# A change to a kernel

A Trainium2 kernel in raw Bass. Each change is traced through the code before it is run; then its result is given, and at the end why.

## The inputs

The reference program's inputs, by name, type and shape:

~~~text
x: float32 [4, 2048, 512]
ctx_768: float32 [4, 77, 384]
L0_xattn_W_text: float32 [512, 512]
L0_xattn_b_text: float32 [512]
L0_xattn_W_audio: float32 [384, 512]
L0_xattn_b_audio: float32 [512]
L0_xattn_W_out: float32 [512, 512]
L0_xattn_b_out: float32 [512]
L0_xattn_g1: float32 [512]
L0_xattn_beta1: float32 [512]
L0_xattn_g2: float32 [512]
L0_xattn_beta2: float32 [512]
L0_xattn_g_out: float32 [512]
L0_xattn_beta_out: float32 [512]
~~~

## The kernel

This version passes the check below. Parts that the changes do not touch are left out, as marked.

~~~python
from contextlib import ExitStack
import concourse.bass as bass
from concourse import mybir
F32 = mybir.dt.float32
F32R = mybir.dt.float32r
ALU = mybir.AluOpType
ACT = mybir.ActivationFunctionType
AX_X = mybir.AxisListType.X
P = 128
EPS = 1e-5
def cross_attention(nc, x, ctx, w_text, b_text, w_audio, b_audio, w_out, b_out,
                    g1, beta1, g2, beta2, g_out, beta_out, out):
    B, L, D = x.shape
    _, S, DA = ctx.shape
    H = w_text.shape[1]
    KD, KA, KH = D // P, DA // P, H // P
    SCALE = float(H) ** -0.5
    assert D == H == 4 * P and DA % P == 0 and S < P
    T = 2
    ROWS = T * P
    STEPS = B * L // ROWS
    PER_BATCH = L // ROWS
    BS = B * S
    KEYS = [(at, min(P, BS - at)) for at in range(0, BS, P)]
# ... lines 25 to 29 left out
    LIN_B, SCORE_B, NX_B = SW - 1, 0, S
    LIN_A, SCORE_A, NX_A = 0, 1, S + 1
    WIDTH = [SW + D] + [D - k * P + SW for k in range(1, KD)]
    OFFSET = [sum(WIDTH[:k]) for k in range(KD)]
    Y_AT = [OFFSET[0] + SW] + OFFSET[1:]
    COLS = sum(WIDTH)
    FEAT_AT = [OFFSET[0]] + [OFFSET[k] + D - k * P for k in range(1, KD)]
    SCORE_AT = [FEAT_AT[0] + SCORE_B] + [FEAT_AT[k] + SCORE_A for k in range(1, KD)]
    LIN_AT = [FEAT_AT[0] + LIN_B] + [FEAT_AT[k] + LIN_A for k in range(1, KD)]
    NX_AT = [FEAT_AT[0] + NX_B] + [FEAT_AT[k] + NX_A for k in range(1, KD)]
    with ExitStack() as stack:
        def sb(name, shape, dt=F32):
            return stack.enter_context(nc.sbuf_tensor(name, shape, dt))
        def sem(name):
            return stack.enter_context(nc.semaphore(name))
        psT = stack.enter_context(nc.psum_tensor("psT", [P, 512], F32))
        psY = stack.enter_context(nc.psum_tensor("psY", [P, T, 1024], F32))
        psE = stack.enter_context(nc.psum_tensor("psE", [P, 512], F32))
        psO = stack.enter_context(nc.psum_tensor("psO", [P, 512], F32))
        psD = stack.enter_context(nc.psum_tensor("psD", [P, 512], F32))
        B_BANK = (psY[:, 0, 0:512], psY[:, 1, 0:512])
        A_BANK = (psY[:, 0, 512:1024], psY[:, 1, 512:1024])
# ... lines 52 to 59 stand in the diff
        gain = sb("gain", [P, H])
        shift = sb("shift", [P, H])
        neg_half = sb("neg_half", [P, 4])
        xs_rows = sb("xs", [P, B, T, X_ROW])
        xs = xs_rows[:, :, :, X_AT:X_AT + D]
        x_hi = sb("x_hi", [P, 2, T, D], F32R)
        x_lo = sb("x_lo", [P, 2, T, D], F32R)
# ... lines 67 to 81 left out
        waste_dve = sb("waste_dve", [P, 4, H + 32], mybir.dt.bfloat16)
        waste_act = sb("waste_act", [P, 2, H], mybir.dt.bfloat16)
        VECS = (g1, g2, beta2, b_audio, beta1, b_text)
        vec_rows = sb("vec_rows", [len(VECS) * KH, P])
        vec_cols = sb("vec_cols", [P, len(VECS) * KH])
        g1s = vec_cols[:, 0:KH]
        bt_rows = sb("bt_rows", [P, H])
        bo_rows = sb("bo_rows", [P, H])
        cd_cols = sb("cd_cols", [P, KH, 2])
# ... lines 91 to 97 stand in the diff
        vT = sb("vT", [P, KH, BS])
        vT_hi = sb("vT_hi", [P, KH, BS], F32R)
        vT_lo = sb("vT_lo", [P, KH, BS], F32R)
        kg_hi = sb("kg_hi", [P, KH, BS], F32R)
        kg_lo = sb("kg_lo", [P, KH, BS], F32R)
        wo_hi = sb("wo_hi", [P, KH, H], F32R)
        wo_lo = sb("wo_lo", [P, KH, H], F32R)
# ... lines 105 to 108 left out
        def borrow(where, n):
            used[where] += n
            assert used[where] <= room[where].shape[1]
            return room[where][:, used[where] - n:used[where]]
# ... lines 113 to 119 stand in the diff
        mean_r = kg_hi[:, 0, 0:P]
        ones = borrow(1, P)
        diag = borrow(1, BS)
        assert len(KEYS) <= KA
# ... lines 124 to 131 stand in the diff
        bt_loaded, bo_loaded = sem("bt_loaded"), sem("bo_loaded")
        gs_loaded, t_copied = sem("gs_loaded"), sem("t_copied")
        mean_r_ready = sem("mean_r_ready")
        ident_ready, ones_ready, gain_ready = sem("ident_ready"), sem("ones_ready"), sem("gain_ready")
        cxT_psum, cxT_ready = sem("cxT_psum"), sem("cxT_ready")
        vec_psum, vec_ready = sem("vec_psum"), sem("vec_ready")
        vT_psum, vT_ready, vT_hi_ready, vT_lo_ready = sem("vT_psum"), sem("vT_ready"), sem("vT_hi_ready"), sem("vT_lo_ready")
        wc_ready, wtT_psum = sem("wc_ready"), sem("wtT_psum")
        wtT_hi_ready, wtT_lo_ready, lin_ready = sem("wtT_hi_ready"), sem("wtT_lo_ready"), sem("lin_ready")
        bc_ready, cd_cols_ready, pick_ready = sem("bc_ready"), sem("cd_cols_ready"), sem("pick_ready")
        cd_rows_psum, cd_rows_ready = sem("cd_rows_psum"), sem("cd_rows_ready")
        g_psum, g_hi, g_lo = sem("g_psum"), sem("g_hi"), sem("g_lo")
        mean_psum, kc_ready, ksq_ready, kvar_psum = sem("mean_psum"), sem("kc_ready"), sem("ksq_ready"), sem("kvar_psum")
# ... lines 145 to 152 stand in the diff
        dve_own, pool_own, act_own = sem("dve_own"), sem("pool_own"), sem("act_own")
# ... lines 154 to 160 stand in the diff
        xT_psum, x_hi_ready, x_lo_ready = sem("xT_psum"), sem("x_hi_ready"), sem("x_lo_ready")
        projB_psum, proj_psum = sem("projB_psum"), sem("proj_psum")
        part_ready, sc_ready, quad_ready = sem("part_ready"), sem("sc_ready"), sem("quad_ready")
# ... lines 164 to 178 left out
        def pipeline(eng, body, first):
# ... lines 180 to 184 left out
            with eng.Fori(first, STEPS // B) as i:
                for b in range(B):
                    body(b, i, lambda lag: True)
            body(0, STEPS // B, lambda lag: lag > 0)
        assert T == 2 and B == 4
        def wait_if_positive(eng, s, per, i, const):
            value = per * B * i + const
            if isinstance(i, int) and value <= 0:
                return
            eng.wait_ge(s, value)
        block = stack.enter_context(nc.Block())
# ... lines 196 to 208 stand in the diff
                    if isinstance(i, int) and i == 0:
                        if b == 0:
                            sp.wait_ge(wtT_psum, KH)
                            sp.wait_ge(lin_ready, KD)
                        if b == 2:
                            for k in range(KD):
                                at, n = Y_AT[k], D - k * P
                                for buf, made in ((proj_hi, g_hi), (proj_lo, g_lo)):
                                    sp.wait_ge(made, k + 1)
                                    one = f32(buf[:, 0:1, at:at + n])
                                    sp.dma_start(f32(buf[:, 1:B, at:at + n]), one.to_broadcast([P, B - 1, n])).then_inc(t_copied, 16)
                            sp.wait_ge(wo_ready, KH)
                    for t in range(T):
                        wait_if_positive(sp, hid_ready, T, i, T * (b - B) + t + 1)
# ... lines 223 to 228 stand in the diff
                            for q in range(B):
                                lo, hi = max(q * S, at), min((q + 1) * S, at + w)
                                if lo < hi:
                                    sp.dma_start(f32(dst[lo - q * S:hi - q * S, q, :]), src[lo - at:hi - at, n, :]).then_inc(val_placed, 16)
                if live(6):
                    q, j = (b - 6) % B, i + (b - 6) // B
                    wait_if_positive(sp, out_ready, T, i, T * (b - 6) + T)
                    dst = out[q, bass.ds(j * ROWS, ROWS), :].rearrange("(p t) d -> p t d", t=T)
                    sp.dma_start(dst, zs[:, q, :, :]).then_inc(out_stored[q], 16)
# ... lines 238 to 255 left out
        def _(pool):
# ... lines 257 to 266 left out
            nc.gpsimd.memset(xs_rows[:, :, :, X_AT + D:X_AT + D + 1], 1.0).then_inc(extras_ready, 1)
            for buf in (proj_hi, proj_lo):
                for k in range(KD):
                    at = FEAT_AT[k]
                    nc.gpsimd.memset(f32(buf[:, :, at:at + SW]), 0.0).then_inc(pool_own, 1)
            pool.wait_ge(pool_own, 2 + 2 * KD)
            for k in range(KD):
                at = NX_AT[k]
                nc.gpsimd.memset(f32(proj_hi[:, :, at:at + 1]), -1.0 / D).then_inc(extras_ready, 1)
            for k in range(KH):
# ... lines 277 to 292 stand in the diff
            def gain_of(b, i, t, lag):
                q = (b - lag) % B
                wait_if_positive(pool, z_ready, T, i, T * (b - lag) + t + 1)
                nc.gpsimd.tensor_tensor(zs[:, q, t, :], zs[:, q, t, :], gain[:], ALU.mult).then_inc(zg_ready, 1)
            def shift_of(b, i, t, lag):
                q = (b - lag) % B
                wait_if_positive(pool, zg_ready, T, i, T * (b - lag) + t + 1)
                nc.gpsimd.tensor_tensor(zs[:, q, t, :], zs[:, q, t, :], shift[:], ALU.add).then_inc(out_ready, 1)
# ... lines 301 to 332 left out
            pool.wait_ge(z_ready, T * (LAST - 2) + 2)
            nc.gpsimd.tensor_tensor(zs[:, q, 1, :], zs[:, q, 1, :], gain[:], ALU.mult).then_inc(zg_ready, 1)
            pool.wait_ge(zg_ready, T * (LAST - 2) + 2)
# ... lines 336 to 375 stand in the diff
                    last = nc.scalar.activation(proj_hi[:, 0, at:at + n], W_BANK[k][:, skip:skip + n], ACT.Copy,
                                                scale=1.0 if skip == 0 else 2.0)
                last.then_inc(g_hi, 1)
# ... lines 379 to 391 stand in the diff
                                     bias=vec_cols[:, 2 * KH + k:2 * KH + k + 1]).then_inc(kT_ready, 1)
                if k >= 1:
                    act.wait_ge(kT_ready, k)
# ... lines 395 to 412 stand in the diff
                wait_if_positive(act, sq_ready, T, i, T * (b - 4) + t + 1)
                nc.scalar.activation(waste_act[:, t, :], hid[:, (b - 3) % 2, t, :], ACT.Square,
                                     bias=sc[:, q, t, S:S + 1],
                                     accum_out=stat[:, (b + 1) % B, T + t:T + t + 1]).then_inc(sq_ready, 1)
            def normalise(b, i, t):
# ... lines 418 to 420 left out
                if t == 0 and (not isinstance(stored, int) or stored > 0):
# ... lines 422 to 436 left out
            def body(b, i, live):
# ... lines 438 to 445 left out
                if live(0):
                    hi_part(b, i, 1)
                if live(2):
                    prob_round(b, i)
                if live(3):
# ... lines 451 to 458 stand in the diff
            nc.scalar.activation(GAIN_P, gain[:], ACT.Copy).then_inc(params_ready, 1)
            nc.scalar.activation(SHIFT_P, shift[:], ACT.Copy).then_inc(params_ready, 1)
            normalise(1, END, 0)
# ... lines 462 to 469 left out
            nc.scalar.activation(zs[:, q, 1, :], hid[:, (LAST - 1) % 2, 1, :], ACT.Identity, bias=shift2[:, q, 1:2],
                                 scale=rstd[:, q, T + 1:T + 2]).then_inc(z_ready, 1)
        @block.vector
        def _(dve):
            own = [0]
            def link(ins):
# ... lines 476 to 482 stand in the diff
                link(nc.vector.tensor_scalar(sums[:, k:k + 1], sums[:, 8 + k:9 + k], -1.0 / H, None, ALU.mult))
# ... lines 484 to 494 stand in the diff
            nc.vector.tensor_scalar(bt_rows[:], bt_rows[:], sums[:, 5:6], None, ALU.add).then_inc(bc_ready, 1)
# ... lines 496 to 525 stand in the diff
                    last = nc.vector.scalar_tensor_tensor(proj_lo[:, 0, at:at + n], W_BANK[k][:, skip:skip + n],
# ... lines 527 to 541 stand in the diff
            for n, (at, w) in enumerate(KEYS):
                last = nc.vector.tensor_scalar(kvar[0:w, n:n + 1], A_BANK[1][0:w, n:n + 1], EPS, None, ALU.add)
# ... lines 544 to 585 stand in the diff
                nc.vector.tensor_tensor(sc_part[:, t, :], psY[:, t, B_AT:B_AT + SC], score_c[:, q, :], ALU.add).then_inc(part_ready, 1)
            def scores_and_quad(b, i, t):
                q = (b - 1) % B
                wait_if_positive(dve, proj_psum, T, i, T * (b - 1) + t + 1)
                wait_if_positive(dve, part_ready, T, i, T * (b - 1) + t + 1)
                at = 512 + D - P + SCORE_A
                nc.vector.tensor_tensor(sc[:, q, t, :], psY[:, t, at:at + SC], sc_part[:, t, :], ALU.add).then_inc(sc_ready, 1)
                nc.vector.tensor_tensor_reduce(out=waste_dve[:, t, 0:QUAD_W], in0=psY[:, t, QUAD_AT:QUAD_AT + QUAD_W],
                                               in1=xs_rows[:, q, t, X_AT - 1:X_AT + D + 1], scale=1.0, scalar=sums[:, 6:7],
# ... lines 595 to 651 left out
            def gained(j, t):
# ... lines 653 to 656 left out
                nc.vector.scalar_tensor_tensor(zs[:, q, t, :], hid[:, j % 2, t, :], sc[:, q, t, S:S + 1], GAIN_P,
                                               ALU.add, ALU.mult).then_inc(gained_ready, 1)
            def scaled(j, t, roots, gains):
# ... lines 660 to 662 left out
                nc.vector.scalar_tensor_tensor(zs[:, q, t, :], zs[:, q, t, :], rstd[:, q, T + t:T + t + 1], SHIFT_P,
                                               ALU.mult, ALU.add).then_inc(out_tail, 1)
            def late_guard(j, at, w, squares):
# ... lines 666 to 678 stand in the diff
            residual(1, END, 0)
            shifted_logits(1, END)
            residual(1, END, 1)
# ... lines 682 to 694 left out
            scaled(LAST, 0, STEPS + 2, 3)
            scaled(LAST, 1, STEPS + 3, 4)
        @block.tensor
# ... lines 698 to 731 stand in the diff
                    last = nc.tensor.matmul(W_BANK[k][:, 0:D - k * P], a[:, h, k * P:(k + 1) * P], w[:, h, k * P:D],
                                            start=(n == 0), stop=(n == len(passes) - 1))
                last.then_inc(g_psum, 1)
            pe.wait_ge(wtT_lo_ready, KH)
            gram(0)
            pe.wait_ge(mean_r_ready, 1)
            pe.wait_ge(vT_hi_ready, KH)
            pe.wait_ge(vT_lo_ready, KH)
            passes = [(k, v) for v in (vT_hi, vT_lo) for k in range(KH)]
            for n, (k, v) in enumerate(passes):
                last = nc.tensor.matmul(A_BANK[0][:, 0:BS], mean_r, v[:, k, :], start=(n == 0), stop=(n == len(passes) - 1))
            last.then_inc(mean_psum, 1)
            pe.wait_ge(ones_ready, 2)
            for k in range(1, KD):
                gram(k)
            pe.wait_ge(ksqsum_ready, KH - 1)
# ... lines 748 to 800 stand in the diff
                wait_if_positive(pe, prob_lo_ready, 1, i, b - 2)
                for t in range(T):
                    last = nc.tensor.transpose(psE[0:S, t * P:(t + 1) * P], prob[:, b % 2, t, :], ident[:])
                last.then_inc(probT_psum, 1)
            def project(b, i, t, between=None):
                q, par = (b - 1) % B, (b - 1) % 2
                if isinstance(i, int) and (i, b, t) == (0, 2, 0):
# ... lines 808 to 818 stand in the diff
                    to = 512 + max(k - 1, 0) * P
                    last = nc.tensor.matmul(psY[:, t, to:to + n0], part[:, par, t, k * P:(k + 1) * P],
                                            w[:, q, at:at + n0], start=(n == 0), stop=(n == len(PASSES) - 1))
                last.then_inc(proj_psum, 1)
            def mix(b, i, t, lag, mixed=psO[:]):
                q = (b - lag) % B
                wait_if_positive(pe, prob_lo_ready, 1, i, b - lag + 1)
                if isinstance(i, int) and (i, b, t) == (0, 2, 0):
# ... lines 827 to 833 stand in the diff
                if live(0):
                    transpose_x(b, i, 0)
                if live(1):
# ... lines 837 to 843 left out
                if live(2):
                    mix(b, i, 0, 2)
            pipeline(pe, body, 1)
# ... lines 847 to 853 stand in the diff
_PRE = "L0_xattn_"
_INS = ["x", "ctx_768"] + [_PRE + n for n in ("W_text", "b_text", "W_audio", "b_audio", "W_out", "b_out",
                                              "g1", "beta1", "g2", "beta2", "g_out", "beta_out")]
# ... lines 857 to 872 left out
~~~

## The check

Each version is built for the chip and then run in the instruction-level simulator with its race detector on. The run must end, and the outputs must be finite and agree with the reference within bounds. A version can fail by a data race, a semaphore race, a deadlock, NaN or inf, wrong values, a read of memory that it has not written, or a refusal by the build. The simulator fills memory that was never written with NaN and refuses most reads of bytes that still belong to an earlier tile. The race detector takes semaphore waits and drains, with what follows from them, as order. Queue order serves between TensorE's matmuls and transposes, except in the row-tile case below; on another engine it does not order a compute instruction's write after an earlier compute instruction's read, whatever the distance. It also counts as data races, when nothing orders them, two engines on one PSUM bank and 32-partition quadrant, reads included; two matmuls from different row tiles of one tiling mode into one bank and quadrant; and two Pool instructions in which different Q7 cores both read or both write the same 16 partitions, the cores being counted from each operand's start partition. A wait on an engine's compute instruction covers its earlier compute instructions. Most reads of SBUF or PSUM bytes last written under another tensor's name are refused, padding included.

## Change 1, to the kernel above

~~~diff
--- before.py
+++ after.py
@@ -52,8 +52,8 @@
         ident = sb("ident", [P, P])
         proj_hi = sb("proj_hi", [P, B, COLS], F32R)
         proj_lo = sb("proj_lo", [P, B, COLS], F32R)
-        val_hi = sb("val_hi", [S, B, H], F32R)
-        val_lo = sb("val_lo", [S, B, H], F32R)
+        val_hi = sb("val_hi", [P, B, H], F32R)
+        val_lo = sb("val_lo", [P, B, H], F32R)
         score_c = sb("score_c", [P, B, SC])
         score_d = psD[:, 0:BS].rearrange("p (b s) -> p b s", b=B)
         floor = psD[:, BS:BS + 2 * T]
@@ -91,7 +91,7 @@
         cd_rows = sb("cd_rows", [2, BS])
         pick = sb("pick", [2, 2, P])
         sums = sb("sums", [P, 16])
-        osums = sb("osums", [P, KH + 1])
+        vmean = sb("vmean", [P, 2, len(KEYS)])
         lin = sb("lin", [P, KD])
         wa = sb("wa", [P, KA, H])
         cxT = sb("cxT", [P, KA, BS])
@@ -113,7 +113,7 @@
         values = borrow(0, B * H)
         vbuf = values[:, 0:len(KEYS) * H].rearrange("p (n h) -> p n h", n=len(KEYS))
         cx = values[:, 0:B * DA].rearrange("p (b d) -> p b d", b=B)[0:S]
-        kSq = borrow(0, KH * BS).rearrange("p (k n) -> p k n", k=KH)
+        kSq0 = borrow(0, BS)
         kSqSum = borrow(0, BS)
         kT = borrow(1, KH * BS).rearrange("p (k n) -> p k n", k=KH)
         mean_of = borrow(1, P)
@@ -124,8 +124,8 @@
         vb_hi = wa[:, 0:len(KEYS), :].bitcast(F32R)
         wt = xs_rows[:, 0:2, :, X_AT:X_AT + D].rearrange("p b t d -> p (b t) d")
         wo = xs_rows[:, 2:4, :, X_AT:X_AT + D].rearrange("p b t d -> p (b t) d")
-        wtT_hi = x_hi[:].rearrange("p c t d -> p (c t) d")
-        wtT_lo = x_lo[:].rearrange("p c t d -> p (c t) d")
+        assert KH * D == B * H
+        wtT_hi, wtT_lo = val_hi, val_lo
         wt_loaded = [sem(f"wt_loaded{k}") for k in range(KD)]
         wa_loaded, wo_loaded = sem("wa_loaded"), sem("wo_loaded")
         ctx_loaded, vec_loaded = sem("ctx_loaded"), sem("vec_loaded")
@@ -145,8 +145,8 @@
         ksqsum_ready, diag_ready, krows_psum = sem("ksqsum_ready"), sem("diag_ready"), sem("krows_psum")
         kvar_ready, krstd_ready, kn_ready, kT_ready = sem("kvar_ready"), sem("krstd_ready"), sem("kn_ready"), sem("kT_ready")
         kg_hi_ready, kg_lo_ready = sem("kg_hi_ready"), sem("kg_lo_ready")
-        osums_ready, wo_centred, wo_hi_ready = sem("osums_ready"), sem("wo_centred"), sem("wo_hi_ready")
-        wo_ready, bo_ready, val_placed = sem("wo_ready"), sem("bo_ready"), sem("val_placed")
+        wo_hi_ready, wo_ready, val_placed = sem("wo_hi_ready"), sem("wo_ready"), sem("val_placed")
+        vsum_ready, vmean_ready = sem("vsum_ready"), sem("vmean_ready")
         val_psum, val_ready, val_hi_ready, val_lo_ready = sem("val_psum"), sem("val_ready"), sem("val_hi_ready"), sem("val_lo_ready")
         m_psum, m_hi, m_lo, cd_psum, cd_ready = sem("m_psum"), sem("m_hi"), sem("m_lo"), sem("cd_psum"), sem("cd_ready")
         extras_ready, lin_hi_ready, lin_lo_ready = sem("extras_ready"), sem("lin_hi_ready"), sem("lin_lo_ready")
@@ -154,7 +154,8 @@
         W_BANK = (psT[:], B_BANK[0], psD[:], psO[:])
         V_BANK = (A_BANK[0], A_BANK[1], B_BANK[1], psE[:])
         VAL_BANK = (psT[:], B_BANK[0], A_BANK[1])
-        M_BANK = (psD[:], psO[:], A_BANK[0], A_BANK[1])
+        KSQ = (kSq0, A_BANK[1][:, 0:BS], B_BANK[1][:, 0:BS], psE[:, 0:BS])
+        M_BANK = (psO[:], B_BANK[0], A_BANK[0], A_BANK[1])
         C_BANK, D_BANK = psE[:], psD[:]
         x_loaded = [[sem(f"x_loaded{b}{t}") for t in range(T)] for b in range(B)]
         out_stored = [sem(f"out_stored{b}") for b in range(B)]
@@ -196,13 +197,12 @@
         @block.sync
         def _(sp):
             wt_rows = w_text.rearrange("(k p) h -> p k h", p=P)
-            for k in range(KD):
+            for k in range(2):
                 sp.dma_start(wt[:, k, :], wt_rows[:, k, :]).then_inc(wt_loaded[k], 16)
-                if k == 1:
-                    sp.dma_start(cx, ctx.rearrange("b s d -> s b d")).then_inc(ctx_loaded, 16)
+            sp.dma_start(cx, ctx.rearrange("b s d -> s b d")).then_inc(ctx_loaded, 16)
             sp.dma_start(wa[:], w_audio.rearrange("(k p) h -> p k h", p=P)).then_inc(wa_loaded, 16)
-            for n, v in enumerate(VECS):
-                sp.dma_start(vec_rows[n * KH:(n + 1) * KH, :], v.rearrange("(k p) -> k p", p=P)).then_inc(vec_loaded, 16)
+            for k in range(2, KD):
+                sp.dma_start(wt[:, k, :], wt_rows[:, k, :]).then_inc(wt_loaded[k], 16)
             sp.dma_start(wo, w_out.rearrange("(k p) h -> p k h", p=P)).then_inc(wo_loaded, 16)
             def body(b, i, live):
                 if live(0):
@@ -223,6 +223,7 @@
                         src = x[b, bass.ds(i * ROWS, ROWS), :].rearrange("(p t) d -> p t d", t=T)[:, t, :]
                         sp.dma_start(xs[:, b, t, :], src).then_inc(x_loaded[b][t], 16)
                 if isinstance(i, int) and (i, b) == (0, B - 1):
+                    sp.wait_ge(m_psum, KD)
                     for n, (at, w) in enumerate(KEYS):
                         for made, src, dst in ((val_hi_ready, f32(vb_hi), val_hi), (val_lo_ready, vbuf, val_lo)):
                             sp.wait_ge(made, n + 1)
@@ -277,16 +278,21 @@
                 pool.wait_ge(vT_ready, k + 1)
                 pool.wait_ge(vT_hi_ready, k + 1)
                 nc.gpsimd.tensor_tensor(vT_lo[:, k, :], vT[:, k, :], f32(vT_hi[:, k, :]), ALU.subtract).then_inc(vT_lo_ready, 1)
-                pool.wait_ge(osums_ready, k + 1)
-                nc.gpsimd.tensor_scalar(wo[:, k, :], wo[:, k, :], 1.0, osums[:, k:k + 1], ALU.mult, ALU.add).then_inc(wo_centred, 1)
-            for k in range(KH):
-                pool.wait_ge(wo_centred, k + 1)
+            for k in range(KH):
                 pool.wait_ge(wo_hi_ready, k + 1)
                 nc.gpsimd.tensor_tensor(wo_lo[:, k, :], wo[:, k, :], f32(wo_hi[:, k, :]), ALU.subtract).then_inc(wo_ready, 1)
-            pool.wait_ge(osums_ready, KH + 1)
-            nc.gpsimd.tensor_scalar(bo_rows[:], bo_rows[:], 1.0, osums[:, KH:KH + 1], ALU.mult, ALU.add).then_inc(bo_ready, 1)
             pool.wait_ge(kvar_ready, 1)
             nc.gpsimd.tensor_tensor(krstd[:, 0:3], kvar[:, 0:3], neg_half[:, 0:3], ALU.pow).then_inc(krstd_ready, 1)
+            pool.wait_ge(lin_ready, KD)
+            pool.wait_ge(extras_ready, 4 + KD)
+            for k in range(KD):
+                at = LIN_AT[k]
+                nc.gpsimd.tensor_copy(proj_hi[:, :, at], lin[:, k:k + 1].to_broadcast([P, B])).then_inc(lin_hi_ready, 1)
+            pool.wait_ge(lin_hi_ready, KD)
+            for k in range(KD):
+                at = LIN_AT[k]
+                nc.gpsimd.tensor_tensor(proj_lo[:, :, at], lin[:, k:k + 1].to_broadcast([P, B]),
+                                        f32(proj_hi[:, :, at]), ALU.subtract).then_inc(lin_lo_ready, 1)
             pool.wait_ge(gs_loaded, 32)
             nc.gpsimd.tensor_scalar(gain[:], gain[:], float(H) ** 0.5, 0.0, ALU.mult, ALU.add).then_inc(gain_ready, 1)
             pool.wait_ge(gain_ready, 1)
@@ -336,40 +342,43 @@
             nc.gpsimd.tensor_tensor(zs[:, q, 1, :], zs[:, q, 1, :], shift[:], ALU.add).then_inc(out_ready, 1)
         @block.scalar
         def _(act):
+            for n, v in enumerate(VECS):
+                act.dma_start(vec_rows[n * KH:(n + 1) * KH, :], v.rearrange("(k p) -> k p", p=P)).then_inc(vec_loaded, 16)
             act.wait_ge(ones_ready, 1)
             nc.scalar.activation(waste_act[:, 0, 0:1], mean_of[:, 0:1], ACT.Exp).then_inc(act_own, 1)
             def load_row(row, v, loaded):
                 act.dma_start(row[:], v.rearrange("(a h) -> a h", a=1).to_broadcast([P, H])).then_inc(loaded, 16)
-            nc.scalar.activation(mean_r, mean_of, ACT.Copy).then_inc(mean_r_ready, 1)
-            for n, k in enumerate((1, 3)):
+            def text_sum(n, k):
                 act.wait_ge(wt_loaded[k], 16)
                 act.wait_ge(act_own, n + 1)
                 nc.scalar.activation(waste_act[:, 0, :], wt[:, k, :], ACT.Copy, scale=-1.0 / H,
                                      accum_out=sums[:, k:k + 1]).then_inc(act_own, 1)
+            def audio(k):
+                act.wait_ge(vT_psum, k + 1)
+                for dst, made in ((vT, vT_ready), (vT_hi, vT_hi_ready)):
+                    nc.scalar.activation(dst[:, k, :], V_BANK[k][:, 0:BS], ACT.Identity,
+                                         bias=vec_cols[:, 3 * KH + k:3 * KH + k + 1]).then_inc(made, 1)
+            nc.scalar.activation(mean_r, mean_of, ACT.Copy).then_inc(mean_r_ready, 1)
+            text_sum(0, 1)
             for k in range(KA):
                 act.wait_ge(cxT_psum, k + 1)
                 nc.scalar.activation(cxT[:, k, :], V_BANK[k][:, 0:BS], ACT.Copy).then_inc(cxT_ready, 1)
             load_row(bt_rows, b_text, bt_loaded)
+            text_sum(1, 3)
+            act.wait_ge(vec_ready, 1)
+            audio(0)
+            audio(1)
+            for k in range(KH):
+                act.wait_ge(wtT_psum, k + 1)
+                nc.scalar.activation(wtT_hi[:, k, :], W_BANK[k], ACT.Copy).then_inc(wtT_hi_ready, 1)
+            audio(2)
+            audio(3)
+            act.wait_ge(wo_loaded, 16)
+            for k in range(KH):
+                nc.scalar.activation(wo_hi[:, k, :], wo[:, k, :], ACT.Copy).then_inc(wo_hi_ready, 1)
             load_row(bo_rows, b_out, bo_loaded)
             load_row(gain, g_out, gs_loaded)
             load_row(shift, beta_out, gs_loaded)
-            for k in range(KH):
-                act.wait_ge(wtT_psum, k + 1)
-                nc.scalar.activation(wtT_hi[:, k, :], W_BANK[k], ACT.Copy).then_inc(wtT_hi_ready, 1)
-            act.wait_ge(vec_ready, 1)
-            act.wait_ge(act_own, 3)
-            for k in range(KH + 1):
-                if k < KH:
-                    act.wait_ge(vT_psum, k + 1)
-                    for dst, made in ((vT, vT_ready), (vT_hi, vT_hi_ready)):
-                        nc.scalar.activation(dst[:, k, :], V_BANK[k][:, 0:BS], ACT.Identity,
-                                             bias=vec_cols[:, 3 * KH + k:3 * KH + k + 1]).then_inc(made, 1)
-                row = wo[:, k, :] if k < KH else bo_rows[:]
-                act.wait_ge(wo_loaded if k < KH else bo_loaded, 16)
-                if k >= 2:
-                    act.wait_ge(osums_ready, k - 1)
-                nc.scalar.activation(waste_act[:, k % 2, :], row, ACT.Copy, scale=-1.0 / H,
-                                     accum_out=osums[:, k:k + 1]).then_inc(osums_ready, 1)
             def t_hi(k):
                 act.wait_ge(g_psum, k + 1)
                 for at, n, skip in ((Y_AT[k], P, 0), (Y_AT[k] + P, D - (k + 1) * P, P))[:KD - k]:
@@ -379,13 +388,14 @@
             t_hi(0)
             for k in range(KH):
                 act.wait_ge(kc_ready, k + 1)
-                nc.scalar.activation(kSq[:, k, :], kT[:, k, :], ACT.Square).then_inc(ksq_ready, 1)
+                act.wait_ge(vT_hi_ready, KH)
+                nc.scalar.activation(KSQ[k], kT[:, k, :], ACT.Square).then_inc(ksq_ready, 1)
             for k in range(1, KD):
                 t_hi(k)
             def value_hi(n):
                 w = KEYS[n][1]
-                act.wait_ge(val_ready, n + 1)
-                nc.scalar.activation(vb_hi[0:w, n, :], vbuf[0:w, n, :], ACT.Copy).then_inc(val_hi_ready, 1)
+                act.wait_ge(vmean_ready, n + 1)
+                nc.scalar.activation(vb_hi[0:w, n, :], vbuf[0:w, n, :], ACT.Identity, bias=vmean[0:w, 1, n:n + 1]).then_inc(val_hi_ready, 1)
             for k in range(KH):
                 act.wait_ge(kn_ready, k + 1)
                 nc.scalar.activation(kT[:, k, :], kT[:, k, :], ACT.Identity,
@@ -395,18 +405,20 @@
                     nc.scalar.activation(kg_hi[:, k - 1, :], kT[:, k - 1, :], ACT.Copy, scale=g1s[:, k - 1:k]).then_inc(kg_hi_ready, 1)
             act.wait_ge(kT_ready, KH)
             nc.scalar.activation(kg_hi[:, KH - 1, :], kT[:, KH - 1, :], ACT.Copy, scale=g1s[:, KH - 1:KH]).then_inc(kg_hi_ready, 1)
-            for n in range(len(KEYS)):
-                value_hi(n)
+            def hi_part(b, i, t):
+                wait_if_positive(act, xT_psum, T, i, T * b + t + 1)
+                wait_if_positive(act, proj_psum, T, i, T * (b - 2) + t + 1)
+                nc.scalar.activation(x_hi[:, b % 2, t, :], psT[:], ACT.Copy).then_inc(x_hi_ready, 1)
+            hi_part(0, 0, 0)
             act.wait_ge(cd_rows_psum, 1)
             nc.scalar.activation(cd_rows[:], C_BANK[0:2, 0:BS], ACT.Copy).then_inc(cd_rows_ready, 1)
+            hi_part(0, 0, 1)
             for k in range(KD):
                 act.wait_ge(m_psum, k + 1)
                 nc.scalar.activation(proj_hi[:, :, SCORE_AT[k]:SCORE_AT[k] + S],
                                      M_BANK[k][:, 0:BS].rearrange("p (b s) -> p b s", b=B), ACT.Copy).then_inc(m_hi, 1)
-            def hi_part(b, i, t):
-                wait_if_positive(act, xT_psum, T, i, T * b + t + 1)
-                wait_if_positive(act, proj_psum, T, i, T * (b - 2) + t + 1)
-                nc.scalar.activation(x_hi[:, b % 2, t, :], psT[:], ACT.Copy).then_inc(x_hi_ready, 1)
+                if k < len(KEYS):
+                    value_hi(k)
             def square(b, i, t):
                 q = (b - 3) % B
                 wait_if_positive(act, hid_ready, T, i, T * (b - 3) + t + 1)
@@ -451,8 +463,6 @@
                     square(b, i, 1)
                 if live(4):
                     normalise(b, i, 1)
-            for t in range(T):
-                hi_part(0, 0, t)
             pipeline(act, body, 1)
             END = STEPS // B
             act.wait_ge(quad_ready, T * LAST + 1)
@@ -476,7 +486,7 @@
                 own[0] += 1
                 ins.then_inc(dve_own, 1)
                 dve.wait_ge(dve_own, own[0])
-            for n in range(2):
+            def centre_text(n):
                 k = 2 * n
                 dve.wait_ge(wt_loaded[k], 16)
                 link(nc.vector.reduce_sum(sums[:, 8 + k:9 + k], wt[:, k, :], axis=AX_X))
@@ -484,11 +494,10 @@
                 nc.vector.tensor_scalar(wt[:, k, :], wt[:, k, :], sums[:, k:k + 1], None, ALU.add).then_inc(wc_ready, 1)
                 dve.wait_ge(act_own, n + 2)
                 nc.vector.tensor_scalar(wt[:, k + 1, :], wt[:, k + 1, :], sums[:, k + 1:k + 2], None, ALU.add).then_inc(wc_ready, 1)
+            centre_text(0)
             dve.wait_ge(vec_psum, 1)
             nc.vector.tensor_copy(vec_cols[:], psE[:, 0:len(VECS) * KH]).then_inc(vec_ready, 1)
-            for k in range(KH):
-                dve.wait_ge(wtT_hi_ready, k + 1)
-                nc.vector.tensor_tensor(wtT_lo[:, k, :], W_BANK[k], f32(wtT_hi[:, k, :]), ALU.subtract).then_inc(wtT_lo_ready, 1)
+            centre_text(1)
             dve.wait_ge(bt_loaded, 16)
             link(nc.vector.reduce_sum(sums[:, 4:5], bt_rows[:], axis=AX_X))
             link(nc.vector.tensor_scalar(sums[:, 5:6], sums[:, 4:5], -1.0 / H, None, ALU.mult))
@@ -496,30 +505,14 @@
             dve.wait_ge(vec_ready, 1)
             nc.vector.scalar_tensor_tensor(cd_cols[:, :, 0], vec_cols[:, 5 * KH:6 * KH], sums[:, 5:6], g1s, ALU.add, ALU.mult).then_inc(cd_cols_ready, 1)
             nc.vector.tensor_scalar(cd_cols[:, :, 1], vec_cols[:, 4 * KH:5 * KH], SCALE, None, ALU.mult).then_inc(cd_cols_ready, 1)
-            for n in range(2):
-                nc.vector.tensor_copy(pick[:, n, :], ident[0:2, n:n + 1].to_broadcast([2, P])).then_inc(pick_ready, 1)
+            for k in range(KH):
+                dve.wait_ge(wtT_hi_ready, k + 1)
+                nc.vector.tensor_tensor(wtT_lo[:, k, :], W_BANK[k], f32(wtT_hi[:, k, :]), ALU.subtract).then_inc(wtT_lo_ready, 1)
             dve.wait_ge(bc_ready, 1)
             dve.wait_ge(wc_ready, KD)
             for k in range(KD):
                 nc.vector.tensor_tensor_reduce(out=waste_dve[:, k, 0:H], in0=wt[:, k, :], in1=bt_rows[:], scale=2.0, scalar=0.0,
                                                op0=ALU.mult, op1=ALU.add, accum_out=lin[:, k:k + 1]).then_inc(lin_ready, 1)
-            dve.wait_ge(lin_ready, KD)
-            nc.vector.tensor_tensor_reduce(out=waste_dve[:, 0, 0:H], in0=bt_rows[:], in1=bt_rows[:], scale=1.0, scalar=0.0,
-                                           op0=ALU.mult, op1=ALU.add, accum_out=sums[:, 6:7]).then_inc(dve_own, 1)
-            own[0] += 1
-            dve.wait_ge(extras_ready, 4 + KD)
-            for k in range(KD):
-                at = LIN_AT[k]
-                nc.vector.tensor_copy(proj_hi[:, :, at], lin[:, k:k + 1].to_broadcast([P, B])).then_inc(lin_hi_ready, 1)
-            dve.wait_ge(dve_own, own[0])
-            dve.wait_ge(lin_hi_ready, KD)
-            for k in range(KD):
-                at = LIN_AT[k]
-                nc.vector.tensor_tensor(proj_lo[:, :, at], lin[:, k:k + 1].to_broadcast([P, B]),
-                                        f32(proj_hi[:, :, at]), ALU.subtract).then_inc(lin_lo_ready, 1)
-            for k in range(KH):
-                dve.wait_ge(wo_centred, k + 1)
-                nc.vector.tensor_copy(wo_hi[:, k, :], wo[:, k, :]).then_inc(wo_hi_ready, 1)
             def t_lo(k):
                 dve.wait_ge(g_hi, k + 1)
                 for at, n, skip in ((Y_AT[k], P, 0), (Y_AT[k] + P, D - (k + 1) * P, P))[:KD - k]:
@@ -527,15 +520,19 @@
                                                           1.0 if skip == 0 else 2.0, f32(proj_hi[:, 0, at:at + n]),
                                                           ALU.mult, ALU.subtract)
                 last.then_inc(g_lo, 1)
+            def lo_part(b, i, t):
+                wait_if_positive(dve, x_hi_ready, T, i, T * b + t + 1)
+                nc.vector.tensor_tensor(x_lo[:, b % 2, t, :], psT[:], f32(x_hi[:, b % 2, t, :]),
+                                        ALU.subtract).then_inc(x_lo_ready, 1)
+            dve.wait_ge(mean_psum, 1)
+            for k in range(KH):
+                nc.vector.tensor_tensor(kT[:, k, :], vT[:, k, :], A_BANK[0][:, 0:BS], ALU.subtract).then_inc(kc_ready, 1)
             t_lo(0)
-            dve.wait_ge(mean_psum, 1)
-            for k in range(KH):
-                nc.vector.tensor_tensor(kT[:, k, :], vT[:, k, :], A_BANK[0][:, 0:BS], ALU.subtract).then_inc(kc_ready, 1)
             for k in range(1, KH):
                 dve.wait_ge(ksq_ready, k + 1)
                 if k > 1:
                     dve.wait_ge(ksqsum_ready, k - 1)
-                nc.vector.tensor_tensor(kSqSum, kSq[:, 0, :] if k == 1 else kSqSum, kSq[:, k, :], ALU.add).then_inc(ksqsum_ready, 1)
+                nc.vector.tensor_tensor(kSqSum, kSq0 if k == 1 else kSqSum, KSQ[k], ALU.add).then_inc(ksqsum_ready, 1)
             link(nc.vector.memset(kvar[:], 1.0))
             t_lo(1)
             dve.wait_ge(kvar_psum, 1)
@@ -544,42 +541,56 @@
             last.then_inc(kvar_ready, 1)
             for k in range(2, KD):
                 t_lo(k)
+            for n in range(2):
+                nc.vector.tensor_copy(pick[:, n, :], ident[0:2, n:n + 1].to_broadcast([2, P])).then_inc(pick_ready, 1)
+            dve.wait_ge(lin_ready, KD)
+            nc.vector.tensor_tensor_reduce(out=waste_dve[:, 0, 0:H], in0=bt_rows[:], in1=bt_rows[:], scale=1.0, scalar=0.0,
+                                           op0=ALU.mult, op1=ALU.add, accum_out=sums[:, 6:7]).then_inc(dve_own, 1)
+            own[0] += 1
             dve.wait_ge(krstd_ready, 1)
             for n, (at, w) in enumerate(KEYS):
                 last = nc.vector.tensor_scalar(diag[0:w, at:at + w], ident[0:w, 0:w], krstd[0:w, n:n + 1], None, ALU.mult)
             last.then_inc(diag_ready, 1)
-            dve.wait_ge(krows_psum, 1)
-            for k in range(KH):
-                nc.vector.scalar_tensor_tensor(kT[:, k, :], kT[:, k, :], vec_cols[:, KH + k:KH + k + 1], A_BANK[0][:, 0:BS],
-                                               ALU.mult, ALU.mult).then_inc(kn_ready, 1)
             def value(n):
                 w = KEYS[n][1]
                 dve.wait_ge(val_psum, n + 1)
-                nc.vector.tensor_tensor(vbuf[0:w, n, :], VAL_BANK[n][0:w, :], bo_rows[0:w, :], ALU.add).then_inc(val_ready, 1)
+                nc.vector.tensor_tensor_reduce(out=vbuf[0:w, n, :], in0=VAL_BANK[n][0:w, :], in1=bo_rows[0:w, :], scale=1.0, scalar=0.0,
+                                               op0=ALU.add, op1=ALU.add, accum_out=vmean[0:w, 0, n:n + 1]).then_inc(val_ready, 1)
+                dve.wait_ge(val_ready, n + 1)
+                nc.vector.tensor_scalar(vmean[0:w, 1, n:n + 1], vmean[0:w, 0, n:n + 1], -1.0 / H, None, ALU.mult).then_inc(vmean_ready, 1)
             def value_lo(n):
                 w = KEYS[n][1]
                 dve.wait_ge(val_hi_ready, n + 1)
-                nc.vector.tensor_tensor(vbuf[0:w, n, :].bitcast(F32R), vbuf[0:w, n, :], f32(vb_hi[0:w, n, :]),
-                                        ALU.subtract).then_inc(val_lo_ready, 1)
-            dve.wait_ge(bo_ready, 1)
+                nc.vector.scalar_tensor_tensor(vbuf[0:w, n, :].bitcast(F32R), vbuf[0:w, n, :], vmean[0:w, 1, n:n + 1],
+                                               f32(vb_hi[0:w, n, :]), ALU.add, ALU.subtract).then_inc(val_lo_ready, 1)
+            dve.wait_ge(bo_loaded, 16)
             value(0)
+            dve.wait_ge(krows_psum, 1)
+            for k in range(KH):
+                nc.vector.scalar_tensor_tensor(kT[:, k, :], kT[:, k, :], vec_cols[:, KH + k:KH + k + 1], A_BANK[0][:, 0:BS],
+                                               ALU.mult, ALU.mult).then_inc(kn_ready, 1)
+            value(1)
             for k in range(KH):
                 dve.wait_ge(kg_hi_ready, k + 1)
                 nc.vector.scalar_tensor_tensor(kg_lo[:, k, :], kT[:, k, :], g1s[:, k:k + 1], f32(kg_hi[:, k, :]),
                                                ALU.mult, ALU.subtract).then_inc(kg_lo_ready, 1)
-            for n in range(1, len(KEYS)):
-                value(n)
-            for n in range(len(KEYS)):
-                value_lo(n)
+            value(2)
+            lo_part(0, 0, 0)
+            lo_part(0, 0, 1)
+            dve.wait_ge(dve_own, own[0])
             for k in range(KD):
                 dve.wait_ge(m_hi, k + 1)
                 dst = slice(SCORE_AT[k], SCORE_AT[k] + S)
                 nc.vector.tensor_tensor(proj_lo[:, :, dst], M_BANK[k][:, 0:BS].rearrange("p (b s) -> p b s", b=B),
                                         f32(proj_hi[:, :, dst]), ALU.subtract).then_inc(m_lo, 1)
-            def lo_part(b, i, t):
-                wait_if_positive(dve, x_hi_ready, T, i, T * b + t + 1)
-                nc.vector.tensor_tensor(x_lo[:, b % 2, t, :], psT[:], f32(x_hi[:, b % 2, t, :]),
-                                        ALU.subtract).then_inc(x_lo_ready, 1)
+                if k == 0:
+                    dve.wait_ge(cd_psum, 1)
+                    nc.vector.tensor_copy(score_c[:, :, 0:S], C_BANK[:, 0:BS].rearrange("p (b s) -> p b s", b=B)).then_inc(cd_ready, 1)
+                    dve.wait_ge(cd_psum, 2)
+                    link(nc.vector.memset(floor, H * EPS))
+                if k < len(KEYS):
+                    value_lo(k)
+            dve.wait_ge(cd_ready, 1)
             def part_of_scores(b, i, t):
                 q = (b - 1) % B
                 wait_if_positive(dve, projB_psum, T, i, T * (b - 1) + t + 1)
@@ -666,13 +677,6 @@
                 dve.wait_ge(sq_ready, squares)
                 nc.vector.scalar_tensor_tensor(stat_eps[:, j % B, at:at + w], stat[:, j % B, at:at + w], H * EPS, floor[:, 0:w],
                                                ALU.add, ALU.max).then_inc(stat_ready, 1)
-            for t in range(T):
-                lo_part(0, 0, t)
-            dve.wait_ge(cd_psum, 1)
-            nc.vector.tensor_copy(score_c[:, :, 0:S], C_BANK[:, 0:BS].rearrange("p (b s) -> p b s", b=B)).then_inc(cd_ready, 1)
-            dve.wait_ge(cd_psum, 2)
-            dve.wait_ge(cd_ready, 1)
-            link(nc.vector.memset(floor, H * EPS))
             pipeline(dve, body, 2)
             END = STEPS // B
             guard(1, END, lambda lag: True)
@@ -698,34 +702,41 @@
         def _(pe):
             def parts3(a_hi, a_lo, b_hi, b_lo):
                 return (a_hi, b_hi), (a_hi, b_lo), (a_lo, b_hi)
-            def keep_busy(count):
+            def keep_busy(count, bank):
                 for n in range(count):
-                    nc.tensor.matmul(B_BANK[1][:, 0:P], ident[:], ident[:], start=True, stop=True)
-            pe.wait_ge(ident_ready, 1)
-            keep_busy(8)
-            for j in range(KD):
-                if j == 2:
-                    pe.wait_ge(ctx_loaded, 16)
-                    for k in range(KA):
-                        for b in range(B):
-                            last = nc.tensor.transpose(V_BANK[k][:, b * S:(b + 1) * S], cx[:, b, k * P:(k + 1) * P], ident[0:S, 0:S])
-                        last.then_inc(cxT_psum, 1)
+                    nc.tensor.matmul(bank[:, 0:P], ident[:], ident[:], start=True, stop=True)
+            def text_transposes(j):
                 pe.wait_ge(wc_ready, j + 1)
                 for k in range(KH):
                     last = nc.tensor.transpose(W_BANK[k][:, j * P:(j + 1) * P], wt[:, j, k * P:(k + 1) * P], ident[:])
                     if j == KD - 1:
                         last.then_inc(wtT_psum, 1)
+            def audio_product(k):
+                for j in range(KA):
+                    last = nc.tensor.matmul(V_BANK[k][:, 0:BS], wa[:, j, k * P:(k + 1) * P], cxT[:, j, :],
+                                            start=(j == 0), stop=(j == KA - 1))
+                last.then_inc(vT_psum, 1)
+            pe.wait_ge(ident_ready, 1)
+            keep_busy(7, psE)
+            text_transposes(0)
+            text_transposes(1)
+            pe.wait_ge(ctx_loaded, 16)
+            for k in range(KA):
+                for b in range(B):
+                    last = nc.tensor.transpose(V_BANK[k][:, b * S:(b + 1) * S], cx[:, b, k * P:(k + 1) * P], ident[0:S, 0:S])
+                last.then_inc(cxT_psum, 1)
+            keep_busy(5, psE)
             pe.wait_ge(vec_loaded, 16 * len(VECS))
             nc.tensor.transpose(psE[:, 0:len(VECS) * KH], vec_rows[:], ident[0:len(VECS) * KH, 0:len(VECS) * KH]).then_inc(vec_psum, 1)
             pe.wait_ge(wa_loaded, 16)
             pe.wait_ge(cxT_ready, KA)
-            for k in range(KH):
-                if k == KH - 1:
-                    pe.wait_ge(vec_ready, 1)
-                for j in range(KA):
-                    last = nc.tensor.matmul(V_BANK[k][:, 0:BS], wa[:, j, k * P:(k + 1) * P], cxT[:, j, :],
-                                            start=(j == 0), stop=(j == KA - 1))
-                last.then_inc(vT_psum, 1)
+            audio_product(0)
+            text_transposes(2)
+            audio_product(1)
+            text_transposes(3)
+            audio_product(2)
+            pe.wait_ge(vec_ready, 1)
+            audio_product(3)
             def gram(k):
                 passes = [(h, a, w) for h in range(KH) for a, w in parts3(wtT_hi, wtT_lo, wtT_hi, wtT_lo)]
                 for n, (h, a, w) in enumerate(passes):
@@ -748,53 +759,59 @@
             for n, (at, w) in enumerate(KEYS):
                 last = nc.tensor.matmul(A_BANK[1][0:w, n:n + 1], kSqSum[:, at:at + w], mean_of[:, 0:1], start=True, stop=True)
             last.then_inc(kvar_psum, 1)
-            def values_product(n):
+            def values_product(n, half=None):
                 at, keys = KEYS[n]
                 passes = [(h, a, w) for h in range(KH) for a, w in parts3(vT_hi, vT_lo, wo_hi, wo_lo)]
                 for m, (h, a, w) in enumerate(passes):
+                    if half is not None and m == len(passes) // 2:
+                        half()
                     last = nc.tensor.matmul(VAL_BANK[n][0:keys, :], a[:, h, at:at + keys], w[:, h, :],
                                             start=(m == 0), stop=(m == len(passes) - 1))
                 last.then_inc(val_psum, 1)
+            def key_scales():
+                pe.wait_ge(diag_ready, 1)
+                for at, w in KEYS:
+                    last = nc.tensor.matmul(A_BANK[0][:, at:at + w], ones[0:w, :], diag[0:w, at:at + w], start=True, stop=True)
+                last.then_inc(krows_psum, 1)
             pe.wait_ge(wo_ready, KH)
+            pe.wait_ge(g_lo, 1)
+            values_product(0)
             pe.wait_ge(g_lo, 2)
-            values_product(0)
-            pe.wait_ge(diag_ready, 1)
-            for at, w in KEYS:
-                last = nc.tensor.matmul(A_BANK[0][:, at:at + w], ones[0:w, :], diag[0:w, at:at + w], start=True, stop=True)
-            last.then_inc(krows_psum, 1)
-            values_product(1)
+            values_product(1, key_scales)
             pe.wait_ge(kvar_ready, 1)
             values_product(2)
-            pe.wait_ge(cd_cols_ready, 2)
-            pe.wait_ge(kT_ready, KH)
-            for h in range(KH):
-                last = nc.tensor.matmul(C_BANK[0:2, 0:BS], cd_cols[:, h, :], kT[:, h, :], start=(h == 0), stop=(h == KH - 1))
-            last.then_inc(cd_rows_psum, 1)
-            pe.wait_ge(kg_lo_ready, KH)
-            pe.wait_ge(g_lo, KD)
-            passes = [(h, a, w) for h in range(KH) for a, w in parts3(wtT_hi, wtT_lo, kg_hi, kg_lo)]
-            for k in range(KD):
-                if k == KD - 1:
-                    pe.wait_ge(val_ready, len(KEYS))
-                for n, (h, a, w) in enumerate(passes):
-                    last = nc.tensor.matmul(M_BANK[k][:, 0:BS], a[:, h, k * P:(k + 1) * P], w[:, h, :],
-                                            start=(n == 0), stop=(n == len(passes) - 1))
-                last.then_inc(m_psum, 1)
             def transpose_x(b, i, t):
                 pe.wait_ge(x_loaded[b][t], 16 * (i + 1))
                 wait_if_positive(pe, x_lo_ready, T, i, T * b + t)
                 for k in range(KD):
                     last = nc.tensor.transpose(psT[:, k * P:(k + 1) * P], xs[:, b, t, k * P:(k + 1) * P], ident[:])
                 last.then_inc(xT_psum, 1)
+            pe.wait_ge(val_ready, 1)
             transpose_x(0, 0, 0)
+            pe.wait_ge(cd_cols_ready, 2)
+            pe.wait_ge(kT_ready, KH)
+            for h in range(KH):
+                last = nc.tensor.matmul(C_BANK[0:2, 0:BS], cd_cols[:, h, :], kT[:, h, :], start=(h == 0), stop=(h == KH - 1))
+            last.then_inc(cd_rows_psum, 1)
+            transpose_x(0, 0, 1)
+            def score_weights(k):
+                passes = [(h, a, w) for h in range(KH) for a, w in parts3(wtT_hi, wtT_lo, kg_hi, kg_lo)]
+                for n, (h, a, w) in enumerate(passes):
+                    if k == 0 and n % 3 == 0:
+                        pe.wait_ge(kg_lo_ready, h + 1)
+                    last = nc.tensor.matmul(M_BANK[k][:, 0:BS], a[:, h, k * P:(k + 1) * P], w[:, h, :],
+                                            start=(n == 0), stop=(n == len(passes) - 1))
+                last.then_inc(m_psum, 1)
+            pe.wait_ge(g_lo, KD)
+            score_weights(0)
             pe.wait_ge(pick_ready, 2)
             pe.wait_ge(cd_rows_ready, 1)
             nc.tensor.matmul(C_BANK[:, 0:BS], pick[:, 0, :], cd_rows[:], start=True, stop=True).then_inc(cd_psum, 1)
-            pe.wait_ge(m_lo, 1)
             nc.tensor.matmul(D_BANK[:, 0:BS], pick[:, 1, :], cd_rows[:], start=True, stop=True).then_inc(cd_psum, 1)
-            pe.wait_ge(m_lo, KD)
+            pe.wait_ge(val_ready, len(KEYS))
+            for k in range(1, KD):
+                score_weights(k)
             pe.wait_ge(lin_lo_ready, KD)
-            transpose_x(0, 0, 1)
             PASSES = [(a, w, k) for k in (1, 0, 2, 3) for a, w in parts3(x_hi, x_lo, proj_hi, proj_lo)]
             def transpose_prob(b, i):
                 wait_if_positive(pe, prob_ready, T, i, T * (b - 2) + T)
@@ -808,11 +825,16 @@
                     pe.wait_ge(t_copied, 2 * 16 * KD)
                 wait_if_positive(pe, x_lo_ready, T, i, T * (b - 1) + t + 1)
                 wait_if_positive(pe, quad_ready, T, i, T * (b - 2) + t + 1)
+                first = isinstance(i, int) and (i, b, t) == (0, 1, 0)
+                if first:
+                    pe.wait_ge(m_lo, 1)
                 for n, (part, w) in enumerate(parts3(x_hi, x_lo, proj_hi, proj_lo)):
                     last = nc.tensor.matmul(psY[:, t, B_AT:512], part[:, par, t, 0:P], w[:, q, 0:SW + P],
                                             start=(n == 0), stop=(n == 2))
                 last.then_inc(projB_psum, 1)
                 for n, (part, w, k) in enumerate(PASSES):
+                    if first and n % 3 == 0:
+                        pe.wait_ge(m_lo, k + 1)
                     if n == 3 and between is not None:
                         between(b, i)
                     at, n0 = (SW + P, D - P) if k == 0 else (OFFSET[k], WIDTH[k])
@@ -827,7 +849,7 @@
                     pe.wait_ge(val_placed, 2 * 16 * SEGMENTS)
                 wait_if_positive(pe, hid_ready, T, i, T * (b - lag) + t)
                 for n, (pr, v) in enumerate(((prob_hi, val_hi), (prob_hi, val_lo), (prob_lo, val_hi))):
-                    last = nc.tensor.matmul(mixed, pr[:, (b - lag) % 2, t * P:(t + 1) * P], v[:, q, :],
+                    last = nc.tensor.matmul(mixed, pr[:, (b - lag) % 2, t * P:(t + 1) * P], v[0:S, q, :],
                                             start=(n == 0), stop=(n == 2))
                 last.then_inc(mix_psum, 1)
             def body(b, i, live):
@@ -847,7 +869,7 @@
             END = STEPS // B
             mix(1, END, 1, 3)
             pe.wait_ge(quad_ready, T * STEPS)
-            keep_busy(8)
+            keep_busy(8, B_BANK[1])
             transpose_prob(1, END)
             mix(1, END, 0, 2)
             mix(2, END, 1, 3, MIX_P)
~~~

### Trace

1. The diff, hunk by hunk.
 - `val_hi`/`val_lo` grow to P rows. `osums` goes and `vmean` comes. `kSq` becomes `kSq0`.
 - `wtT_hi`/`wtT_lo` become `val_hi`/`val_lo` instead of `x_hi`/`x_lo`.
 - Semaphores `osums_ready`, `wo_centred`, `bo_ready` go; `vsum_ready`, `vmean_ready` come.
 - `KSQ` puts three squares in PSUM. `M_BANK` becomes `(psO, B_BANK[0], A_BANK[0], A_BANK[1])`.
 - SP: load order changes and `m_psum` is awaited before the value copies.
 - Pool: `wo` centring is dropped and the `LIN_AT` columns are taken over.
 - ACT: vector loads, reordered audio and text, `wo_hi`, early `hi_part`, `value_hi` with a bias.
 - DVE: split `centre_text`, later `t_lo(0)`, `value` with a sum, `lo_part` before the `m_lo` loop.
 - PE: reordered preamble, `score_weights`, `m_lo` waits moved into `project`, mixing over `v[0:S, ...]`.

2. Do the value copies overwrite `wtT` too soon? `wtT_hi` has shape [P, 4, 512], the same as `val_hi`. Its last readers are the `score_weights` matmuls. `sp.wait_ge(m_psum, KD)` follows all of them, and the DVE subtraction that read `wtT_hi` precedes `wtT_lo_ready`, awaited by PE. Closed.

3. Does the load of x destroy `wt` or `wo`? b=0 waits `wtT_psum` KH and `lin_ready` KD; b=2 waits `wo_ready` KH, and Pool's `wo_lo` read itself waited for ACT's `wo_hi_ready`. Nothing centres `wo` any more. Closed.

4. Squares in PSUM. `KSQ[1..3]` use A_BANK[1], B_BANK[1] and psE, formerly `V_BANK[1..3]`. ACT waits `vT_hi_ready` KH, so its own audio reads are done. DVE read psE for `vec_cols` before `vec_ready`, which PE awaits ahead of `audio_product(3)`. While squares run, PE's grams 1 to 3 write B_BANK[0], psD, psO: other banks. DVE waits `ksq_ready` k+1 while ACT goes on to the next bank. PE's `kvar` matmul in A_BANK[1] waits `ksqsum_ready` 3. Closed.

5. `keep_busy(5, psE)` follows the context transposes. With KA=4 it would overwrite `V_BANK[3]` under ACT. However, the old vector transpose wrote psE with no wait on `cxT_ready` either, so the passing version means KA is 3 at most; `len(KEYS) <= KA` and three value banks give 3. psE is not read by ACT there.

6. Value banks. `values_product(0)` in psT waits `g_lo` 1, so both readers of gram 0 are done. Product 1 in B_BANK[0] waits `g_lo` 2. Product 2 in A_BANK[1] waits `kvar_ready`. `key_scales` in A_BANK[0] waits `diag_ready`, later on DVE than the `kc` reads. `vmean[...,1,n]` is written by DVE before `vmean_ready`, which ACT awaits before the bias read. Subtracting the row mean after adding `bo_rows` gives the centring that the old code made on weights and bias. Closed.

7. Is there a wait cycle? PE: values 0, 1 (scales within), 2, then `val_ready` 1. DVE: diag, value 0, kn, value 1, `kg_lo`, value 2, `lo_part`. Value 1 needs `val_psum` 2, which needs `diag_ready`, already issued. `lo_part(0,0,1)` needs `x_hi_ready` 2, from ACT after `cd_rows`; `cd_rows` needs only `kT_ready`. `score_weights(0)` needs `kg_lo`, earlier on DVE. The loop's `cd_psum` needs `score_weights(0)`. No cycle.

8. Scratch and scalars: `act_own` goes 1, 2, 3 and DVE waits 2 then 3. `sums[:, 6:7]` is covered by `dve.wait_ge(dve_own, own[0])`. The `LIN_AT` copies on Pool wait `extras_ready` 4+KD. Closed.

9. Score-weight banks on the writing side. psO waits `g_lo` KD. B_BANK[0] and A_BANK[1] wait `val_ready` 3. A_BANK[0]'s scale rows were read before `kn_ready`, hence before `kT_ready`. Closed.

10. Who writes those banks next? The removed `pe.wait_ge(m_lo, KD)` stood before the main loop. Now `project(1, 0, 0)` does `if first: pe.wait_ge(m_lo, 1)`, then
 `nc.tensor.matmul(psY[:, t, B_AT:512], ...)` with t=0. That is bank psY[:, 0, 0:512], B_BANK[0], which is `M_BANK[1]`. Its readers are ACT (`m_hi` 2) and DVE (`m_lo` 2). `m_lo` 1 covers only psO's product.

11. Does another wait close it? `x_lo_ready` ≥ 1 in `project` and, in `transpose_x(1,0,0)`, `x_lo_ready` ≥ 2: both values come from `lo_part(0,0,0)` and `lo_part(0,0,1)`, issued on DVE before the `m_lo` loop. `quad_ready` has value T*(-1)+1, not positive, so it is skipped. `lin_lo_ready` is Pool's, from `lin`. `x_loaded[1][0]` hangs on `wtT_psum` and `lin_ready`. `val_ready` 3 precedes the loop as well. None reaches `m_lo` 2.

12. The same question for the A half: the first pass is k=1, with `pe.wait_ge(m_lo, 2)`, writing `psY[:, 0, 512...]`, A_BANK[0] = `M_BANK[2]`, whose readers finish only with `m_lo` 3. The wait for 3 comes later, for k=2. So a second access is loose, by the same pattern: the waits match operands (`proj` columns), not output banks. The t=1 half is safe, since t=0 has by then waited for `m_lo` 4.

13. Lines 837 to 843 are left out. They open under `if live(1)`, where the first project belongs; a `transpose_x(1,0,1)` ahead of it would wait `x_lo_ready` 3 and close both places, but no printed line shows one. The Trainium skill's PSUM page says that a TensorE write against a ScalarE or VectorE read in one bank and quadrant raises a collision whatever the columns, so disjoint columns would not help. In time, PE runs two more products and a transpose between, so values might come out right, yet nothing orders the accesses.

14. Weighing: preamble, aliasing and wait order hold. The forecast is that the first `projB` matmul into B_BANK[0], unordered with the ACT and DVE reads of `M_BANK[1]`, is reported as a data race; the A_BANK[0] write follows it. What stays uncertain is the order in the unprinted PE body.

Verdict before the run: it fails with a data race (chance of passing: 17 in 100).

### Result

The version failed with a data race.

~~~text
PsumBankConflict: PSUM bank conflict (core 0): PE WRITE(psY) and the earlier Activation READ(psY) both use PSUM bank 1, partitions 0-31, and nothing orders them: the earlier instruction is Activation instruction #58 and engine PE is only synchronized with Activation instructions through #56.
Prior Instruction I-587 : ACT Activation wait:S[m_psum]>=2 out=[dt.float32r@proj_hi_set+977:[[6400, 128], [1600, 4], [1, 77]]] in=[dt.float32@psY_set:[[2048, 128], [1, 308]], 0, 1, 0] func=ActivationFunctionType.Copy  update:S[m_hi]++1
Current Instruction I-1745 :  PE Matmult wait:S[m_lo]>=1 out=[dt.float32@psY_set+304:[[2048, 128], [1, 208]]] in=[dt.float32r@proj_hi_set:[[6400, 128], [1, 208]], dt.float32r@x_hi_set:[[2048, 128], [1, 128]]] start_tensor_calc=True stop_tensor_calc=False tile_size=(128, 128) tile_position=(0, 0) 
~~~

## Trying a fix

Steps 10 and 12 found both places. The message's Activation #58, waiting m_psum 2, is the M_BANK[1] read; I-1745 waits only m_lo 1. Reordering M_BANK to follow the k order of project's writes lets the existing waits cover banks and operands together, without later waits.

~~~diff
--- before.py
+++ after.py
@@ -156,5 +156,5 @@
         VAL_BANK = (psT[:], B_BANK[0], A_BANK[1])
         KSQ = (kSq0, A_BANK[1][:, 0:BS], B_BANK[1][:, 0:BS], psE[:, 0:BS])
-        M_BANK = (psO[:], B_BANK[0], A_BANK[0], A_BANK[1])
+        M_BANK = (B_BANK[0], A_BANK[0], psO[:], A_BANK[1])
         C_BANK, D_BANK = psE[:], psD[:]
         x_loaded = [[sem(f"x_loaded{b}{t}") for t in range(T)] for b in range(B)]
~~~

m_lo 1 now closes the reads of B_BANK[0] before projB, and m_lo 2 those of A_BANK[0] before the k=1 pass; m_lo 4 precedes t=1. The new risk is score_weights(0) entering B_BANK[0] early, but its first wait, kg_lo_ready 1, follows value(1) on the vector queue. A_BANK[0] follows val_ready 3 and psO follows g_lo KD. No wait is added, so no new cycle; a fault hidden later in the loop or tail is the main doubt. Chance of passing: 86 in 100.

The patched version passed the check.

The pass bears out the cause: reordering `M_BANK` puts each bank's last read under a wait that `project` already made, for both places, in a version that was not run on a chip. It cures the fault without a new wait. Nothing of the change is given up; psO merely moves to the third product. The A_BANK[0] place was never reported by a run, so its fault rests on the code.

## Why change 1 failed

The deciding rule is in the message and on the Trainium skill's PSUM page: two engines on one bank and quadrant must be ordered, reads included. Before the change, `pe.wait_ge(m_lo, KD)` stood ahead of the main loop and covered every reader of the score-weight banks. An overlap on a chip would raise `PSUM_COLLISION` and can corrupt the read; whether the two overlap in time there is not run.

The trace in hindsight. Steps 10 and 11 decided it, and they hold. Step 12's second place follows from the code but was not run to; the patched version lacks it, since A_BANK[0] is now `M_BANK[1]`.

Step 7 is false in "`cd_rows` needs only `kT_ready`": PE also waits `cd_cols_ready` 2 there, and `transpose_x(0, 0, 0)` with its waits comes first; these too are met by earlier work, so no cycle arises.

Step 13 left a doubt over a possible `transpose_x(1, 0, 1)` in unprinted lines; the result settles it for the first place. Step 5 took the upper bound on KA from the passing version's order; that is an inference, and it was not needed, since the printed shape of `ctx_768`, [4, 77, 384], gives `KA = DA // P` = 3 directly.

To carry over. When one wait for all readers is split into staged waits by operand column, check for each matmul that the stage reached, or another wait ahead of the matmul, also covers the last reader of the PSUM bank it writes.
